# A change to a kernel

A Trainium2 kernel in raw Bass. Each change is traced through the code before it is run; then its result is given, and at the end why.

## The inputs

From the reference program:

~~~python
kernel_name = 'mk_adj_resnorm_d2_adj_r2_edbdba'
_drawn_inputs = setup_inputs
def setup_inputs(seed: int=0):
    np.random.seed(seed)
    _w = jnp.asarray
    def _rec_inputs():
        import jax
        import jax.numpy as jnp
        _gk = jax.random.key(seed)
        x = -0.0005207 + 1.001 * jax.random.normal(jax.random.fold_in(_gk, 1), (8192, 128), jnp.float32)
        _a = jax.random.bernoulli(jax.random.fold_in(_gk, 2), 0.000488281, (8192, 8192))
        _a = jnp.logical_or(_a, jnp.swapaxes(_a, -1, -2))
        _a = jnp.logical_or(_a, jnp.eye(8192, dtype=bool))
        adj = _a.astype(jnp.int32)
        return (x, adj)
    x, adj = _rec_inputs()
    def _L0_gnn_setup():
        import jax, jax.numpy as jnp
        import numpy as np
        ALPHA = 0.2
        MASK_VAL = -9000000000000000.0
        key = jax.random.key(seed)
        k1, k2, k3, k4 = jax.random.split(key, 4)
        N, Fin, Fout = (4096, 128, 128)
        h = jax.random.normal(k1, (N, Fin), dtype=jnp.float32)
        adj = jax.random.randint(k2, (N, N), 0, 2, dtype=jnp.int32)
        W = jax.random.normal(k3, (Fin, Fout), dtype=jnp.float32) * 0.06
        a = jax.random.normal(k4, (2 * Fout, 1), dtype=jnp.float32) * 0.06
        return {'h': h, 'adj': adj, 'W': W, 'a': a}
    _L0_gnn_all = _L0_gnn_setup()
    _L0_gnn_in = {k: v for k, v in _L0_gnn_all.items() if k in ('W', 'a')}
    del _L0_gnn_all
    def _L1_gnn_setup():
        import jax, jax.numpy as jnp
        import numpy as np
        N = 8192
        F_IN = 128
        F_OUT = 128
        key = jax.random.key(seed)
        k1, k2, k3 = jax.random.split(key, 3)
        x = jax.random.normal(k1, (N, F_IN), dtype=jnp.float32)
        adj = jax.random.randint(k2, (N, N), 0, 2, dtype=jnp.int32)
        stdv = np.sqrt(6.0 / (2 * F_IN + F_OUT)).astype(np.float32)
        weight = jax.random.uniform(k3, (2 * F_IN, F_OUT), dtype=jnp.float32, minval=-stdv, maxval=stdv)
        bias = jnp.zeros((F_OUT,), dtype=jnp.float32)
        return {'x': x, 'adj': adj, 'weight': weight, 'bias': bias}
    _L1_gnn_all = _L1_gnn_setup()
    _L1_gnn_in = {k: v for k, v in _L1_gnn_all.items() if k in ('weight', 'bias')}
    del _L1_gnn_all
    return {'x': x, 'adj': adj, 'L0_gnn_W': _L0_gnn_in['W'], 'L0_gnn_a': _L0_gnn_in['a'], 'L1_gnn_weight': _L1_gnn_in['weight'], 'L1_gnn_bias': _L1_gnn_in['bias']}
def setup_inputs(seed=0):
    import zlib
    import numpy as np
    out = dict(_drawn_inputs(seed))
    spreads = {'L1_gnn_bias': (0.0, 0.1)}
    factors = {}
    for name, (base, spread) in spreads.items():
        noise = np.random.default_rng([zlib.crc32(name.encode()), seed]).standard_normal(out[name].shape)
        drawn = base * np.exp(spread * noise) if base else spread * noise
        out[name] = jnp.asarray(drawn.astype(out[name].dtype))
    for name, factor in factors.items():
        out[name] = (out[name] * factor).astype(out[name].dtype)
    return out
~~~

## The kernel

This version passes the check below. Parts that the changes do not touch are left out, as marked.

~~~python
from contextlib import ExitStack
import concourse.bass as bass
from concourse import mybir
ALU = mybir.AluOpType
ACT = mybir.ActivationFunctionType
AX = mybir.AxisListType
F32 = mybir.dt.float32
BF16 = mybir.dt.bfloat16
F16 = mybir.dt.float16
F8 = mybir.dt.float8e4
U16 = mybir.dt.uint16
U8 = mybir.dt.uint8
I32 = mybir.dt.int32
P = 128
BITS = 16
WPT = P // BITS
TPG = 2
GROUP = TPG * P
PAIR = 2
TILES = PAIR * TPG
ROWS = TILES * P
WPR = ROWS // BITS
UNIT = 16
HALF = 8
MASK_SLOTS = 8
EDGE_SLOTS = 4
EDGES = 0x4040
BIG = 2.0 ** 88
X_SCALE = 2.0 ** 11
# ... lines 30 to 34 left out
RING_1 = 4
EPS = 1e-5
ALPHA = 0.2
def adj_resnorm_kernel(nc, x, adj, w0, a0, w1, b1, consts, out):
    N, F = x.shape
    NG = N // GROUP
    NJ = N // P
# ... lines 42 to 48 stand in the diff
    WPU = UNIT * WPR
    NR = N // ROWS
# ... lines 51 to 57 stand in the diff
            return ctx.enter_context(nc.sbuf_tensor(name, shape, dt))
        def sem(name):
            return ctx.enter_context(nc.semaphore(name))
        words = sb("words", [P, NG, NJ * WPR // PAIR], U16)
        factors = sb("factors", [P, 2, NJ, PITCH], F16)
        adj_space = sb("adj_space", [P, N], I32)
        edge_ring = sb("edge_ring", [P, EDGE_SLOTS, UNIT, P], U16)
        level_ring = sb("level_ring", [P, MASK_SLOTS, HALF, P], U16)
# ... lines 66 to 69 left out
        one = sb("one", [P, 24], F32)
        mean_row = sb("mean_row", [P, FD], F32)
        part_sums = sb("part_sums", [P, TPG, ROW], F32)
# ... lines 73 to 79 stand in the diff
        x_sums = sb("x_sums", [P, NX], F32)
        wide_flag = sb("wide_flag", [P, 1], I32)
        top_low = sb("top_low", [P, 4], F32)
        wide_one = sb("wide_one", [P, 8], F32)
        ident = consts_sb[:, 0:P]
        s_col, t_col, t_big, e_col, f_col, u_col, v_col, y_col, uy_col, vy_col, e_den, f_den = \
            (cols[:, k, :] for k in range(12))
# ... lines 87 to 93 stand in the diff
        exp_in = part_sums[:, :, 0:F]
        wh = words[:, NG // 2:, :].rearrange("p g w -> p (g w)").bitcast(F32)[:, 0:NJ * F]\
            .rearrange("p (j f) -> p j f", f=F)
        early = words[:, 2:NG // 2, :].rearrange("p g w -> p (g w)").bitcast(F32)
        sizes, at, early_of = dict(product=3 * UNIT * F, wq=F + 2, w_turn=P, a_sb=2,
# ... lines 99 to 105 left out
        x_t = product[:, 2, 0:2 * XB, :].rearrange("p (k j) f -> p k (j f)", k=2)
        wq, w_turn, a_sb, s_turn, sum_xb = (early_of[n] for n in ("wq", "w_turn", "a_sb", "s_turn", "sum_xb"))
# ... lines 108 to 120 stand in the diff
        consts_in, w0_in, a0_in, w1_in, bias_in = (sem(n) for n in "consts_in w0_in a0_in w1_in bias_in".split())
# ... lines 122 to 131 stand in the diff
        mean_made, mean_ok, one_row_ok = (sem(n) for n in "mean_made mean_ok one_row_ok".split())
        t_top_ok, t_max_ok, wh_one_ok, wh_max_ok = (sem(n) for n in "t_top_ok t_max_ok wh_one_ok wh_max_ok".split())
        neg_ok, y_ok_col, uy_ok, exp_cols_ok, t_big_ok = (sem(n) for n in "neg_ok y_col_ok uy_ok exp_cols_ok t_big_ok".split())
        guard_ok, inv_ok, scale_ok, den_ok, den_hi_ok = (sem(n) for n in "guard_ok inv_ok scale_ok den_ok den_hi_ok".split())
        ef_ok, product_ok, high_ok, e_low_ok, f_low_ok = (
            sem(n) for n in "ef_ok product_ok high_ok e_low_ok f_low_ok".split())
# ... lines 138 to 163 stand in the diff
        s_rows = s_dram[0:NJ, :].rearrange("(g j) p -> g (j p)", g=NG)
        t_row_dram = s_dram[NJ:2 * NJ, :].rearrange("j p -> (j p)")
# ... lines 166 to 183 left out
        def _(sp):
# ... lines 185 to 226 left out
            for k in range(NJ // HALF):
                sp.wait_ge(mask_used, 8 * (NG - 1) + k + 1 + MASK_SLOTS)
                if k == NJ // HALF - 2:
                    load_x(NG - 1)
                    store_x1(NG - 2)
# ... lines 232 to 238 stand in the diff
                sp.wait_ge(w_max, i + 1)
                sp.dma_start(adj_all, adj_rows[i]).then_inc(w_adj_in, 16)
                sp.wait_ge(w_y, i + 1)
                sp.dma_start(rows_x[:, 0, :], x_tile[i]).then_inc(w_x_in, 16)
            with sp.If(wide > 0):
                for k in range(NJ // HALF):
                    sp.wait_ge(parts_in[k], 16)
# ... lines 246 to 248 left out
                sp.sem_inc(w_stored, 32)
                sp.dma_start(t_all, t_row_dram.partition_broadcast(P)).then_inc(w_t_in, 16)
                sp.dma_start(wh_all, wh_dram.rearrange("(j p) f -> p j f", p=P)).then_inc(w_wh_in, 16)
                with sp.Fori(0, NJ) as i:
                    wide_loads(i)
                    sp.wait_ge(w_x1, i + 1)
                    sp.dma_start(x1_tile[i], rows_y[:, 0, :]).then_inc(w_stored, 16)
# ... lines 256 to 276 stand in the diff
            def load_adj(n, c, first=False):
                if not first:
                    pool.wait_ge(packed, UPG * (n - 1) + c + 1)
                    pool.sem_inc(adj_free, 1)
                pool.dma_start(adj_ring[:, c, :, :], adj_tiles[n, :, :, c * COLS:(c + 1) * COLS]).then_inc(adj_in[c], 16)
            pool.memset(minus_half, -0.5).then_inc(half_ok, 1)
# ... lines 283 to 296 left out
            def loads(n, cs):
# ... lines 298 to 315 left out
        def _(act):
# ... lines 317 to 339 left out
            def scores(g, slot, h, first=False):
                if not (first and h < MASK_SLOTS):
                    act.wait_ge(mask_used, 8 * g + h + 1)
                    act.sem_inc(slot_free, 1)
                for j in range(HALF):
                    a = act.activation(level_bytes[:, h % MASK_SLOTS, j, :], s_row[:, slot, :], ACT.Relu,
# ... lines 346 to 366 stand in the diff
                act.wait_ge(s_row_in[slot], 16 * loads)
                for h in range(8):
                    scores(g, slot, h)
                    if second and h == UPG + 1:
# ... lines 371 to 378 stand in the diff
                        copy_words(*next_words[h // 2])
                    if h == 6:
                        exponential(g - 1)
            for c in range(UPG):
# ... lines 383 to 395 left out
                if c == 0:
                    act.wait_ge(uy_ok, 2)
                    act.activation(u_col, uy_col, ACT.Exp).then_inc(exp_cols_ok, 1)
                    act.activation(v_col, vy_col, ACT.Exp).then_inc(exp_cols_ok, 1)
# ... lines 400 to 402 left out
            with act.Fori(2, NR - 1) as n:
                group(PAIR * n, 0, n + 1, {1: (n, 3), 3: (n + 1, 0)})
                group(PAIR * n + 1, 1, n + 1, {1: (n + 1, 1), 3: (n + 1, 2)})
# ... lines 406 to 412 stand in the diff
                with act.Fori(0, NJ) as i:
# ... lines 414 to 417 left out
                    for q in range(NX):
                        act.wait_ge(w_turned, NX * i + q + 1)
                        act.wait_ge(w_sum, NX * i + q + 1)
                        act.activation(prob_t[q % 2], turn_ps[q % 2][:, :], ACT.Copy).then_inc(w_copied, 1)
                    act.wait_ge(w_elu_in, i + 1)
# ... lines 423 to 447 stand in the diff
            pe.sem_inc(mask1_used, RING_1)
            pe.wait_ge(consts_in, 16)
            pe.wait_ge(w0_in, 16)
            pe.transpose(turn_ps[0][:, 0:P], wq[:, 0:F], ident).then_inc(w0_turned, 1)
# ... lines 452 to 500 left out
            def multiply(g, h, factors_in=False, first=False, pack_chunk=None):
                pe.wait_ge(mask_ok, 8 * g + h + 1)
                pe.sem_inc(masks_there, 1)
                for a in range(2 * TPG):
                    b, neg = a // 2, a % 2
# ... lines 506 to 518 stand in the diff
                        if a == 2 * TPG - 1 and j == HALF - 1:
                            m.then_inc(mask_used, 1)
                        if pack_chunk is not None and j % 2:
# ... lines 522 to 524 left out
            def group(g, packs):
                for c in range(UPG):
                    for h in (2 * c, 2 * c + 1):
                        n, pack_chunk = packs.get(c, (0, None)) if h % 2 else (0, None)
                        if pack_chunk is not None:
# ... lines 530 to 535 stand in the diff
                for h in (2 * c, 2 * c + 1):
# ... lines 537 to 545 left out
            with pe.If(is_wide(pe) > 0):
# ... lines 547 to 556 left out
                with pe.Fori(0, NJ) as i:
                    pe.wait_ge(w_exp, 2 * i + 2)
                    pe.wait_ge(w_hidden, i + 1)
                    for q in range(NX):
                        wide_turn(i, q)
                        pe.wait_ge(w_copied, NX * i + q + 3)
                        for j in range(XB):
                            m = pe.matmul(acc[0][:, 0:F], prob_t[q % 2][:, j * P:(j + 1) * P], wh_all[:, XB * q + j, :],
                                          start=(q == 0 and j == 0), stop=(q == NX - 1 and j == XB - 1))
# ... lines 566 to 629 stand in the diff
                weight = 2.0 ** (TILES * (a + 2 * e)) / F8_ONE
                if i:
                    dve.wait_ge(pack_w_ok, i)
                    dve.scalar_tensor_tensor(out=pack_w[:, 0, :], in0=digit, scalar=weight, in1=pack_w[:, 0, :],
                                             op0=ALU.mult, op1=ALU.add).then_inc(pack_w_ok, 1)
# ... lines 635 to 696 left out
            def unpack(n, q, c, ring, slot):
                src = row_words[:, n, c * WPU:(c + 1) * WPU].rearrange("p (j w) -> p j w", j=UNIT)
                for b in range(TPG):
                    for a in range(2):
                        k = TILES * a + TPG * q + b
                        at = b * (P // 2) + a * WPR
                        to = ring[:, slot, :, at:at + WPR]
                        if k < 7:
                            d = dve.tensor_scalar(to, src, 6 - k, EDGES, ALU.logical_shift_left, ALU.bitwise_and)
                        else:
                            d = dve.tensor_scalar(to, src, k - 6, EDGES, ALU.logical_shift_right, ALU.bitwise_and)
                return d
# ... lines 709 to 719 left out
            dve.tensor_scalar(y_col, s_col, t_max, None, ALU.add).then_inc(y_ok_col, 1)
# ... lines 721 to 726 stand in the diff
            dve.wait_ge(den_hi_ok, 2)
            for k, den in enumerate((e_den, f_den)):
                dve.tensor_tensor(factors[:, k, :, ROW - 1], den, factors[:, k, :, F], ALU.subtract)\
# ... lines 730 to 762 left out
            def low_of(n, done):
                c, k = n // 2, n % 2
                js = slice(c * UNIT, (c + 1) * UNIT)
                dve.wait_ge(high_ok, n + 1)
                dve.tensor_tensor(factors[:, k, js, FD:FD + F], product[:, n % 3, :, :], factors[:, k, js, 0:F],
# ... lines 768 to 783 stand in the diff
                dve.tensor_tensor(nd, nd, row_sums[:, :, FD:ROW], ALU.add).then_inc(nd_ok, 1)
            def fill_empty(g):
                dve.wait_ge(flag_ok, g + 1)
# ... lines 787 to 797 left out
            def elu_and_residual(g, first=False):
                dve.wait_ge(exp_ok, g + 1)
                dve.scalar_tensor_tensor(out=hidden, in0=hidden, scalar=0.0, in1=exp_in, op0=ALU.max, op1=ALU.add)\
                    .then_inc(elu_ok, 1)
                dve.wait_ge(elu_ok, g + 1)
                dve.wait_ge(rows_in, 16 * (g + 1))
                if not first:
# ... lines 805 to 815 stand in the diff
                dve.tensor_scalar(flag, row_sums[:, :, F], 0.0, None, ALU.is_equal).then_inc(flag_ok, 1)
# ... lines 817 to 842 stand in the diff
                if 1 in joins:
# ... lines 844 to 869 left out
            with dve.Fori(2, NR - 1) as n:
                group(n, 0, {0: (n + 1, 0), 3: (n + 1, 1)})
# ... lines 872 to 911 stand in the diff
            fill_empty(NG - 1)
# ... lines 913 to 919 stand in the diff
                STEPS = 18
# ... lines 921 to 952 left out
                dve.bn_stats(stats[:, 0, :], rows_y[:, 0, :]).then_inc(w_stats, 1)
                dve.wait_ge(ones_ok, 1)
                dve.wait_ge(w_stats, i + 1)
                dve.bn_aggr(mv[:, 0, :], stats[:, 0, :]).then_inc(w_mv, TPG)
                dve.wait_ge(w_rstd, TPG * (i + 1))
                dve.tensor_scalar(rows_y[:, 0, :], rows_y[:, 0, :], mv[:, 0, 0:1], rstd[:, 0:1],
# ... lines 959 to 965 stand in the diff
                dve.wait_ge(w_t_in, 16)
                dve.sem_inc(w_hidden, 1)
# ... lines 968 to 990 stand in the diff
    from concourse import mybir as _mybir
# ... lines 992 to 1007 left out
~~~

## The check

Each version is built for the chip and then run in the instruction-level simulator with its race detector on. The run must end, and the outputs must be finite and agree with the reference within bounds. A version can fail by a data race, a semaphore race, a deadlock, NaN or inf, wrong values, a read of memory that it has not written, or a refusal by the build. The simulator fills memory that was never written with NaN and refuses most reads of bytes that still belong to an earlier tile.

## Change 1, to the kernel above

~~~diff
--- before.py
+++ after.py
@@ -42,7 +42,9 @@
     UPG = NJ // UNIT
     FD = F + 1
     ROW = 2 * FD
-    PITCH = ROW + (-ROW) % 8
+    WIDE_ROW = ROW + 1
+    PITCH = WIDE_ROW + (-WIDE_ROW) % 8
+    PARTS = 2 * F
     XB = 4
     NX = NJ // XB
     COLS = UNIT * P
@@ -51,7 +53,7 @@
     s_dram = nc.dram_tensor("s_and_t", [2 * NJ, P], F32, kind="Internal").ap()
     wh_dram = nc.dram_tensor("wh_rows", [N, F], F32, kind="Internal").ap()
     x1_dram = nc.dram_tensor("x1_rows", [N, F], F32, kind="Internal").ap()
-    parts_dram = nc.dram_tensor("x1_parts", [N, ROW], F16, kind="Internal").ap()
+    parts_dram = nc.dram_tensor("x1_parts", [N, PARTS], F16, kind="Internal").ap()
     ctx = ExitStack()
     with ctx:
         def sb(name, shape, dt):
@@ -73,7 +75,7 @@
         row_sums = sb("row_sums", [P, TPG, ROW], F32)
         rows_x = sb("rows_x", [P, TPG, F], F32)
         rows_y = sb("rows_y", [P, TPG, F], F32)
-        parts = sb("parts", [P, TPG, ROW], F16)
+        parts = sb("parts", [P, TPG, PARTS], F16)
         stats = sb("stats", [P, TPG, 6], F32)
         mv = sb("mv", [P, TPG, 2], F32)
         wh_top = sb("wh_top", [P, NX], F32)
@@ -87,7 +89,8 @@
         t_max, _, wh_max, wh_one, neg_t, neg_ft, inv_wh, scale_e, ones, sum_x = (one[:, k:k + 1] for k in range(10))
         t_max, t_spread = top_low[:, 2:3], wide_one[:, 7:8]
         half_max, row_max, neg_max, half_sum, row_sum = (wide_one[:, a:b] for a, b in ((0, 2), (2, 3), (3, 4), (4, 6), (6, 7)))
-        minus_half, inv_den, flag, var_eps, rstd, minus_mean, shift = (one[:, k:k + 2] for k in range(10, 24, 2))
+        minus_half, inv_den, flag, var_eps, rstd, pos_edges = (one[:, k:k + 2] for k in range(10, 22, 2))
+        degree, inv_degree = y_col, uy_col
         nd = row_sums[:, :, 0:FD]
         hidden = row_sums[:, :, 0:F]
         scaled = row_sums[:, :, FD:FD + F]
@@ -108,13 +111,15 @@
         adj_ring = adj_space[:, :].bitcast(U8).rearrange("p (s t c) -> p s t c", s=ADJ_SLOTS, t=TILES)
         joined = adj_space[:, :].rearrange("p (s t c) -> p s t c", s=ADJ_SLOTS, t=TILES)
         row_words = words[:, :, :].rearrange("p (n q) w -> p n (q w)", q=PAIR)
-        ring_1 = adj_space[:, :].bitcast(U16)[:, 0:RING_1 * UNIT * P]\
-            .rearrange("p (s j r) -> p s j r", s=RING_1, j=UNIT)
+        ring_1 = adj_space[:, :].bitcast(U16).rearrange("p (s j r) -> p s j r", s=RING_1, j=UNIT)
         ring_1_bytes = ring_1.bitcast(F8)
         late = edge_ring[:, 0, :, :].rearrange("p j r -> p (j r)").bitcast(F32)
         w1_sb = late[:, 0:2 * F].rearrange("p (k o) -> p k o", k=2)
         bias_row = late[:, 2 * F:3 * F]
-        turned = level_ring[:, 0, :, :].rearrange("p j r -> p (j r)").bitcast(F32)[:, 0:2 * TPG * P]
+        last = level_ring[:, :, :, :].rearrange("p s j r -> p (s j r)").bitcast(F32)
+        x1_turned, sums_turned = (last[:, k * TILES * P:(k + 1) * TILES * P] for k in range(2))
+        x1_in, y_ring = (last[:, k * 2 * TILES * F:(k + 1) * 2 * TILES * F].rearrange("p (s b f) -> p s b f", s=2, b=TILES)
+                         for k in (1, 2))
         acc = [ctx.enter_context(nc.psum_tensor(f"acc{k}", [P, 512], F32)) for k in range(2 * TPG)]
         pack_ps = [ctx.enter_context(nc.psum_tensor(f"pack_ps{k}", [P, 512], F32)) for k in range(2)]
         turn_ps = [ctx.enter_context(nc.psum_tensor(f"turn_ps{k}", [P, 512], F32)) for k in range(2)]
@@ -122,10 +127,10 @@
         x_in_sem = [sem(f"x_in{k}") for k in range(NX // 2)]
         adj_in = [sem(f"adj_in{c}") for c in range(ADJ_SLOTS)]
         s_row_in = [sem("s_row_in0"), sem("s_row_in1")]
-        rows_in, rows1_in = sem("rows_in"), sem("rows1_in")
+        rows_in, rows1_in = sem("rows_in"), [sem("rows1_in0"), sem("rows1_in1")]
         parts_in = [sem(f"parts_in{k}") for k in range(NJ // HALF)]
         s_out, x1_out, parts_out, y_out = (sem(n) for n in "s_out x1_out parts_out y_out".split())
-        pack_w_ok, ones_ok, half_ok, tail_ok = (sem(n) for n in "pack_w_ok ones_ok half_ok tail_ok".split())
+        pack_w_ok, ones_ok, half_ok = (sem(n) for n in "pack_w_ok ones_ok half_ok".split())
         w0_turned, w_turn_ok, wa_made, wa_ok = (sem(n) for n in "w0_turned w_turn_ok wa_made wa_ok".split())
         x_turned, x_t_ok, wh_made, wh_ok, top_ok = (sem(n) for n in "x_turned x_t_ok wh_made wh_ok top_ok".split())
         s_turned, s_turn_ok, sum_x_ok, sum_xb_ok = (sem(n) for n in "s_turned s_turn_ok sum_x_ok sum_xb_ok".split())
@@ -138,26 +143,27 @@
         joined_tiles, joined_ok, packed, words_ok, unpacked = (sem(n) for n in "joined_tiles joined_ok packed words_ok unpacked".split())
         score_ok, mask_ok, mask_used, acc_done, neg_ready = (sem(n) for n in "score_ok mask_ok mask_used acc_done neg_ready".split())
         slot_free, masks_there, sums_read, adj_free = (sem(n) for n in "slot_free masks_there sums_read adj_free".split())
-        pos_copied, neg_added, nd_ok, flag_ok, full_ok, inv_den_ok, hidden_ok, exp_in_ok, exp_ok, elu_ok = (
-            sem(n) for n in "pos_copied neg_added nd_ok flag_ok full_ok inv_den_ok hidden_ok exp_in_ok exp_ok elu_ok".split())
-        y_ok, stats_ok, mv_ok, var_ok, rstd_ok, minus_ok, shift_ok, x1_ok, high_part, low_part = (
-            sem(n) for n in "y_ok stats_ok mv_ok var_ok rstd_ok minus_ok shift_ok x1_ok high_part low_part".split())
-        fill_ok, relu_ok, scaled_ok = sem("fill_ok"), sem("relu_ok"), sem("scaled_ok")
+        pos_scaled, neg_added, nd_ok, flag_ok, full_ok, inv_den_ok, hidden_ok, exp_in_ok, exp_ok, elu_ok = (
+            sem(n) for n in "pos_scaled neg_added nd_ok flag_ok full_ok inv_den_ok hidden_ok exp_in_ok exp_ok elu_ok".split())
+        y_ok, stats_ok, mv_ok, var_ok, rstd_ok, x1_ok, high_part, low_part = (
+            sem(n) for n in "y_ok stats_ok mv_ok var_ok rstd_ok x1_ok high_part low_part".split())
         (low_ok, spread_ok, wide_ok, wh_saved, wh_out, w_t_in, w_wh_in, w_adj_in, w_x_in, w_stored, w_parts_in, w_step,
          w_max, w_exp, w_turned, w_copied, w_sum, w_hidden, w_elu_in, w_elu, w_y, w_stats, w_mv, w_var, w_rstd, w_x1, w_high,
          w_low, w_masks) = (sem(n) for n in (
             "low_ok spread_ok wide_ok wh_saved wh_out w_t_in w_wh_in w_adj_in w_x_in w_stored w_parts_in w_step "
             "w_max w_exp w_turned w_copied w_sum w_hidden w_elu_in w_elu w_y w_stats w_mv w_var w_rstd w_x1 w_high "
             "w_low w_masks").split())
-        mask1_ok, mask1_used, acc1_done, copied1, nd1_ok, inv1_ok, mean1_ok, turned1, turned1_ok, proj1_ok, xb1_ok = (
-            sem(n) for n in ("mask1_ok mask1_used acc1_done copied1 nd1_ok inv1_ok mean1_ok turned1 turned1_ok "
-                             "proj1_ok xb1_ok").split())
+        mask1_ok, mask1_used, sum_copied, inv1_ok, turned1, turned1_ok, proj_x_ok, proj1_ok, biased, xb1_ok = (
+            sem(n) for n in ("mask1_ok mask1_used sum_copied inv1_ok turned1 turned1_ok proj_x_ok "
+                             "proj1_ok biased xb1_ok").split())
+        edge_col_ok, degree_ok = sem("edge_col_ok"), sem("degree_ok")
         y1_ok, stats1_ok, mv1_ok, var1_ok, rstd1_ok, out_ok = (
             sem(n) for n in "y1_ok stats1_ok mv1_ok var1_ok rstd1_ok out_ok".split())
         x_tiles = x.rearrange("(j p) f -> p j f", p=P)
         adj_tiles = adj.rearrange("(n t p) c -> n p t c", n=NR, t=TILES)
         out_rows = out.rearrange("(g b p) f -> g p b f", g=NG, p=P)
         x_rows = x.rearrange("(g b p) f -> g p b f", g=NG, p=P)
+        x1_blocks = x1_dram.rearrange("(n b p) f -> n p b f", n=NR, p=P)
         x1_rows = x1_dram.rearrange("(g b p) f -> g p b f", g=NG, p=P)
         parts_rows = parts_dram.rearrange("(g b p) f -> g p b f", g=NG, p=P)
         parts_tiles = parts_dram.rearrange("(j p) f -> p j f", p=P)
@@ -232,7 +238,7 @@
                 if k == NJ // HALF - 1:
                     store_x1(NG - 1)
                 sp.wait_ge(parts_out, 16 * GPH * (k + 1))
-                sp.dma_start(factors[:, 0, HALF * k:HALF * (k + 1), 0:ROW], parts_tiles[:, HALF * k:HALF * (k + 1), :])\
+                sp.dma_start(factors[:, 0, HALF * k:HALF * (k + 1), 0:PARTS], parts_tiles[:, HALF * k:HALF * (k + 1), :])\
                     .then_inc(parts_in[k], 16)
             sp.wait_ge(x1_out, 16 * NG)
             def wide_loads(i):
@@ -256,21 +262,26 @@
                     sp.wait_ge(w_low, i + 1)
                     sp.dma_start(parts_tile[i], parts[:, 0, :]).then_inc(w_stored, 16)
                 sp.wait_ge(w_stored, 32 * (NJ + 1))
-                sp.dma_start(factors[:, 0, :, 0:ROW], parts_tiles).then_inc(w_parts_in, 16)
-            def rows_1(g):
-                sp.dma_start(rows_x[:, :, :], x1_rows[g]).then_inc(rows1_in, 16)
-            def store_1(g):
-                sp.wait_ge(out_ok, TPG * (g + 1))
-                sp.dma_start(out_rows[g], rows_y[:, :, :]).then_inc(y_out, 16)
-            rows_1(0)
+                sp.dma_start(factors[:, 0, :, 0:PARTS], parts_tiles).then_inc(w_parts_in, 16)
+            def rows_1(n, slot, first=False):
+                if not first:
+                    sp.wait_ge(turned1, n - 1)
+                    sp.wait_ge(biased, n - 1)
+                sp.dma_start(x1_in[:, slot, :, :], x1_blocks[n]).then_inc(rows1_in[slot], 16)
+            def store_1(n, slot):
+                for q in range(PAIR):
+                    sp.wait_ge(out_ok, TPG * (PAIR * n + q + 1))
+                    sp.dma_start(out_rows[PAIR * n + q], y_ring[:, slot, TPG * q:TPG * (q + 1), :]).then_inc(y_out, 16)
+            rows_1(0, 0, True)
+            rows_1(1, 1, True)
             sp.dma_start(w1_sb, w1.rearrange("(k f) o -> f k o", k=2)).then_inc(w1_in, 16)
             sp.dma_start(bias_row, b1.partition_broadcast(P)).then_inc(bias_in, 16)
-            with sp.Fori(1, NG) as g:
-                sp.wait_ge(turned1, g)
-                sp.wait_ge(xb1_ok, g)
-                rows_1(g)
-                store_1(g - 1)
-            store_1(NG - 1)
+            with sp.Fori(1, NR // 2) as m:
+                for slot in range(2):
+                    rows_1(2 * m + slot, slot)
+                    store_1(2 * m + slot - 2, slot)
+            store_1(NR - 2, 0)
+            store_1(NR - 1, 1)
             sp.wait_ge(y_out, 16 * NG)
         @block.gpsimd
         def _(pool):
@@ -346,21 +357,12 @@
                                        bias=t_big[:, h * HALF + j:h * HALF + j + 1], scale=-BIG,
                                        saturate=False)
                 a.then_inc(score_ok, 1)
-            def copy_positive(g, first=False):
-                if not first:
-                    act.wait_ge(elu_ok, g)
-                for b in range(TPG):
-                    act.wait_ge(acc_done, 3 * g + 2 * b + 1)
-                    act.activation(part_sums[:, b, :], acc[2 * b][:, 0:ROW], ACT.Copy,
-                                   scale=u_col[:, bass.ds(TPG * g + b, 1)]).then_inc(pos_copied, 1)
             def exponential(g):
                 act.wait_ge(exp_in_ok, g + 1)
                 act.activation(exp_in, exp_in, ACT.Exp).then_inc(exp_ok, 1)
             def high_parts(g, first=False):
                 act.wait_ge(x1_ok, TPG * (g + 1))
-                if first:
-                    act.wait_ge(tail_ok, 2)
-                else:
+                if not first:
                     act.wait_ge(parts_out, 16 * g)
                 act.activation(parts[:, :, 0:F], rows_y[:, :, :], ACT.Copy, scale=X_SCALE).then_inc(high_part, 1)
             def group(g, slot, loads, next_words, before_last=None, second=False):
@@ -371,8 +373,6 @@
                         act.wait_ge(wh_saved, 1)
                         act.wait_ge(e_low_ok, UPG)
                         act.wait_ge(f_low_ok, UPG)
-                    if h == 2:
-                        copy_positive(g - 1, second)
                     if h == UPG and not second:
                         high_parts(g - 2, before_last)
                     if h % 2 and h // 2 in next_words:
@@ -406,7 +406,6 @@
             group(NG - 2, 0, NR, {1: (NR - 1, 3)})
             group(NG - 1, 1, NR, {})
             high_parts(NG - 2)
-            copy_positive(NG - 1)
             exponential(NG - 1)
             high_parts(NG - 1)
             with act.If(is_wide(act) > 0):
@@ -423,25 +422,25 @@
                     act.activation(mean_row[:, 0:F], mean_row[:, 0:F], ACT.Exp).then_inc(w_elu, 1)
                     act.wait_ge(w_x1, i + 1)
                     act.activation(parts[:, 0, 0:F], rows_y[:, 0, :], ACT.Copy, scale=X_SCALE).then_inc(w_high, 1)
-            def copy_sums(g, first=False):
-                if first:
-                    act.wait_ge(elu_ok, NG)
-                else:
-                    act.wait_ge(nd1_ok, g)
-                act.wait_ge(acc1_done, g + 1)
-                act.activation(part_sums[:, 0, :], acc[0][:, 0:ROW], ACT.Copy).then_inc(copied1, 1)
-                act.wait_ge(mask1_used, UPG * (g + 1) + RING_1)
-                act.activation(part_sums[:, 1, :], acc[1][:, 0:ROW], ACT.Copy).then_inc(copied1, 1)
-            def copy_turned_1(g, first=False):
-                act.wait_ge(turned1, g + 1)
+            def copy_turned_1(n, first=False):
+                act.wait_ge(turned1, n + 1)
                 if not first:
-                    act.wait_ge(proj1_ok, g)
-                act.activation(turned, turn_ps[0][:, :], ACT.Copy).then_inc(turned1_ok, 1)
-            copy_sums(0, True)
-            copy_turned_1(0, True)
-            with act.Fori(1, NG) as g:
-                copy_sums(g)
-                copy_turned_1(g)
+                    act.wait_ge(proj_x_ok, n)
+                act.activation(x1_turned, turn_ps[0][:, :], ACT.Copy).then_inc(turned1_ok, 1)
+            def copy_sums(n, slot, first=False):
+                act.wait_ge(mask1_used, UPG * (n + 1) + RING_1)
+                if not first:
+                    act.wait_ge(proj1_ok, PAIR * n)
+                for q in range(PAIR):
+                    cs = slice(q * GROUP, (q + 1) * GROUP)
+                    act.activation(sums_turned[:, cs], pack_ps[slot][:, cs], ACT.Copy).then_inc(sum_copied, 1)
+            for n in range(2):
+                copy_turned_1(n, n == 0)
+                copy_sums(n, n, n == 0)
+            with act.Fori(1, NR // 2) as m:
+                for slot in range(2):
+                    copy_turned_1(2 * m + slot)
+                    copy_sums(2 * m + slot, slot)
         @block.tensor
         def _(pe):
             pe.sem_inc(mask_used, MASK_SLOTS)
@@ -506,13 +505,13 @@
                     if factors_in and a < 2:
                         pe.wait_ge((e_low_ok, f_low_ok)[neg], h // 2 + 1)
                     if h == 0 and not first:
-                        pe.wait_ge(neg_added if neg else pos_copied, TPG * (g - 1) + b + 1)
+                        pe.wait_ge(neg_added if neg else pos_scaled, TPG * (g - 1) + b + 1)
                         pe.sem_inc(sums_read, 1)
                     for j in range(HALF):
                         jj = h * HALF + j
                         mask = level_bytes[:, h % MASK_SLOTS, j, b * P:(b + 1) * P] if neg else \
                             edge_bytes[:, (h // 2) % EDGE_SLOTS, (h % 2) * HALF + j, b * P:(b + 1) * P]
-                        m = pe.matmul(acc[a][:, 0:ROW], mask, factors[:, neg, jj, 0:ROW],
+                        m = pe.matmul(acc[a][:, 0:WIDE_ROW], mask, factors[:, neg, jj, 0:WIDE_ROW],
                                       start=(jj == 0), stop=(jj == NJ - 1))
                         if h == 7 and a < 2 * TPG - 1 and j == HALF - 1:
                             m.then_inc(acc_done, 1)
@@ -530,6 +529,7 @@
                             packable(n, pack_chunk)
                         multiply(g, h, pack_chunk=pack_chunk)
             pe.wait_ge(den_hi_ok, 4)
+            pe.wait_ge(edge_col_ok, 1)
             for c in range(UPG):
                 if c < UPG - 1:
                     pack_bits(c + 1)
@@ -566,64 +566,70 @@
                         m.then_inc(w_sum, 1)
                 pe.wait_ge(w_parts_in, 16)
                 pe.wait_ge(w_masks, UPG)
-            def multiply_1(g, c, first=False):
-                pe.wait_ge(mask1_ok, UPG * g + c + 1)
+            def multiply_1(n, slot, c, first=False):
+                if c == 0 and not first:
+                    pe.wait_ge(sum_copied, PAIR * (n - 1))
+                    pe.sem_inc(sums_read, 1)
+                pe.wait_ge(mask1_ok, UPG * n + c + 1)
                 pe.sem_inc(masks_there, 1)
-                for b in range(TPG):
-                    if c == 0 and first:
-                        pe.wait_ge(neg_added if b else pos_copied, TPG * (NG - 1) + 1)
-                    elif c == 0:
-                        pe.wait_ge(copied1, TPG * (g - 1) + b + 1)
-                        pe.sem_inc(sums_read, 1)
-                    for j in range(UNIT):
-                        jj = c * UNIT + j
-                        if first and b == 0 and j % HALF == 0:
-                            pe.wait_ge(parts_in[jj // HALF], 16)
-                        m = pe.matmul(acc[b][:, 0:ROW], ring_1_bytes[:, c, j, b * P:(b + 1) * P], factors[:, 0, jj, 0:ROW],
-                                      start=(jj == 0), stop=(jj == NJ - 1))
-                    if c == UPG - 1 and b == 0:
-                        m.then_inc(acc1_done, 1)
+                for j in range(UNIT):
+                    jj = c * UNIT + j
+                    if first and j % HALF == 0 and slot == 0:
+                        pe.wait_ge(parts_in[jj // HALF], 16)
+                    for part in range(2):
+                        m = pe.matmul(pack_ps[slot][:, :], factors[:, 0, jj, part * F:(part + 1) * F],
+                                      ring_1_bytes[:, c, j, :], start=(jj == 0 and part == 0),
+                                      stop=(jj == NJ - 1 and part == 1))
                 m.then_inc(mask1_used, 1)
-            def turn_rows(g, first=False):
-                pe.wait_ge(mean1_ok, TPG * (g + 1))
-                pe.wait_ge(rows1_in, 16 * (g + 1))
+            def turn_rows(n, slot, loads, first=False):
+                pe.wait_ge(rows1_in[slot], 16 * loads)
                 if not first:
-                    pe.wait_ge(turned1_ok, g)
-                for k, rows in enumerate((hidden, rows_x)):
-                    for b in range(TPG):
-                        m = pe.transpose(turn_ps[0][:, (TPG * k + b) * P:(TPG * k + b + 1) * P], rows[:, b, :], ident)
+                    pe.wait_ge(turned1_ok, n)
+                for b in range(TILES):
+                    m = pe.transpose(turn_ps[0][:, b * P:(b + 1) * P], x1_in[:, slot, b, :], ident)
                 m.then_inc(turned1, 1)
-            def project(g, first=False):
-                pe.wait_ge(turned1_ok, g + 1)
+            def project_x(n, first=False):
+                pe.wait_ge(turned1_ok, n + 1)
                 if first:
                     pe.wait_ge(w1_in, 16)
                 else:
-                    pe.wait_ge(y1_ok, g)
-                for b in range(TPG):
-                    for k in range(2):
-                        m = pe.matmul(turn_ps[1][:, b * F:(b + 1) * F],
-                                      turned[:, (TPG * k + b) * P:(TPG * k + b + 1) * P], w1_sb[:, k, :],
-                                      start=(k == 0), stop=(k == 1))
-                m.then_inc(proj1_ok, 1)
-            def group_1(g, first=False, second=False):
+                    pe.wait_ge(xb1_ok, n)
+                for b in range(TILES):
+                    m = pe.matmul(turn_ps[1][:, b * F:(b + 1) * F], x1_turned[:, b * P:(b + 1) * P], w1_sb[:, 1, :],
+                                  start=True, stop=True)
+                m.then_inc(proj_x_ok, 1)
+            def project_sums(n, first=False):
+                if first:
+                    pe.wait_ge(neg_added, TPG * NG)
+                else:
+                    pe.wait_ge(y1_ok, PAIR * n)
+                for q in range(PAIR):
+                    pe.wait_ge(sum_copied, PAIR * n + q + 1)
+                    for b in range(TPG):
+                        m = pe.matmul(acc[q][:, b * F:(b + 1) * F],
+                                      sums_turned[:, (TPG * q + b) * P:(TPG * q + b + 1) * P], w1_sb[:, 0, :],
+                                      start=True, stop=True)
+                    m.then_inc(proj1_ok, 1)
+            def block_1(n, slot, loads, first=False, second=False):
                 for c in range(UPG):
-                    multiply_1(g, c, first)
+                    multiply_1(n, slot, c, first or second)
                     if c == 0 and not first:
-                        turn_rows(g - 1, second)
-                    if c == 1 and not first:
-                        project(g - 1, second)
-            group_1(0, first=True)
-            group_1(1, second=True)
-            with pe.Fori(2, NG) as g:
-                group_1(g)
-            turn_rows(NG - 1)
-            project(NG - 1)
+                        project_sums(n - 1, second)
+                    if c == 1:
+                        turn_rows(n, slot, loads, first)
+                    if c == 2:
+                        project_x(n, first)
+            pe.wait_ge(words_ok, UPG * NR)
+            block_1(0, 0, 1, first=True)
+            block_1(1, 1, 1, second=True)
+            with pe.Fori(1, NR // 2) as m:
+                for slot in range(2):
+                    block_1(2 * m + slot, slot, m + 1)
+            project_sums(NR - 1)
         @block.vector
         def _(dve):
             dve.memset(ones, 1.0).then_inc(ones_ok, 1)
             dve.memset(mean_row[:, F:FD], 1.0).then_inc(one_row_ok, 1)
-            dve.memset(parts[:, :, F:FD], 1.0).then_inc(tail_ok, 1)
-            dve.memset(parts[:, :, ROW - 1:ROW], 0.0).then_inc(tail_ok, 1)
             dve.wait_ge(consts_in, 16)
             for i, (a, e) in enumerate(((0, 0), (0, 1), (1, 0), (1, 1))):
                 digit = ident.rearrange("p (a w e) -> p a w e", a=2, e=2)[:, a, :, e]
@@ -721,6 +727,7 @@
             dve.wait_ge(den_ok, 2)
             for k, den in enumerate((e_den, f_den)):
                 dve.tensor_copy(factors[:, k, :, F], den).then_inc(den_hi_ok, 1)
+            dve.memset(factors[:, :, :, ROW:WIDE_ROW], 1.0).then_inc(edge_col_ok, 1)
             dve.wait_ge(y_ok_col, 1)
             dve.tensor_scalar(uy_col, y_col, 1.0 - ALPHA, 0.0, ALU.mult, ALU.min).then_inc(uy_ok, 1)
             dve.tensor_scalar(vy_col, y_col, ALPHA - 1.0, 0.0, ALU.mult, ALU.min).then_inc(uy_ok, 1)
@@ -768,16 +775,25 @@
                                   ALU.subtract)\
                     .then_inc(done, 1)
             def add_negative(g, first=False):
-                if not first:
+                if first:
+                    dve.wait_ge(exp_cols_ok, 4)
+                else:
                     dve.wait_ge(y_ok, g)
                 for b in range(TPG):
-                    dve.wait_ge(pos_copied, TPG * g + b + 1)
+                    tile = bass.ds(TPG * g + b, 1)
+                    dve.wait_ge(acc_done, 3 * g + 2 * b + 1)
+                    dve.tensor_copy(pos_edges[:, b:b + 1], acc[2 * b][:, ROW:WIDE_ROW])
+                    dve.tensor_scalar(part_sums[:, b, :], acc[2 * b][:, 0:ROW], u_col[:, tile], None, ALU.mult)\
+                        .then_inc(pos_scaled, 1)
                     if b == 0:
                         dve.wait_ge(acc_done, 3 * g + 2)
                     else:
                         dve.wait_ge(mask_used, 8 * (g + 1) + MASK_SLOTS)
+                    dve.wait_ge(pos_scaled, TPG * g + b + 1)
+                    dve.tensor_tensor(degree[:, tile], acc[2 * b + 1][:, ROW:WIDE_ROW], pos_edges[:, b:b + 1], ALU.add)\
+                        .then_inc(degree_ok, 1)
                     dve.scalar_tensor_tensor(out=row_sums[:, b, :], in0=acc[2 * b + 1][:, 0:ROW],
-                                             scalar=v_col[:, bass.ds(TPG * g + b, 1)], in1=part_sums[:, b, :],
+                                             scalar=v_col[:, tile], in1=part_sums[:, b, :],
                                              op0=ALU.mult, op1=ALU.add).then_inc(neg_added, 1)
             def add_low_sums(g):
                 dve.wait_ge(neg_added, TPG * (g + 1))
@@ -805,11 +821,11 @@
                     dve.wait_ge(x1_out, 16 * g)
                 dve.scalar_tensor_tensor(out=rows_y[:, :, :], in0=hidden, scalar=-1.0, in1=rows_x[:, :, :],
                                          op0=ALU.add, op1=ALU.add).then_inc(y_ok, 1)
-                statistics(g, stats_ok)
+                statistics(g, rows_y, y_ok, stats_ok)
                 aggregate(g, stats_ok, mv_ok)
             def low_parts(g):
                 dve.wait_ge(high_part, g + 1)
-                dve.scalar_tensor_tensor(out=parts[:, :, FD:FD + F], in0=rows_y[:, :, :], scalar=X_SCALE,
+                dve.scalar_tensor_tensor(out=parts[:, :, F:PARTS], in0=rows_y[:, :, :], scalar=X_SCALE,
                                          in1=parts[:, :, 0:F], op0=ALU.mult, op1=ALU.subtract).then_inc(low_part, 1)
             def find_empty(g):
                 dve.wait_ge(nd_ok, g + 1)
@@ -817,26 +833,26 @@
             def invert_sum(g):
                 dve.wait_ge(full_ok, g + 1)
                 dve.reciprocal(inv_den, row_sums[:, :, F]).then_inc(inv_den_ok, 1)
-            def statistics(g, stats_sem, rows_ok=None):
-                dve.wait_ge(y_ok if rows_ok is None else rows_ok, g + 1)
+            def statistics(g, rows, rows_ok, stats_sem):
+                dve.wait_ge(rows_ok, g + 1)
                 for b in range(TPG):
-                    d = dve.bn_stats(stats[:, b, :], rows_y[:, b, :])
+                    d = dve.bn_stats(stats[:, b, :], rows[:, b, :])
                 d.then_inc(stats_sem, 1)
             def aggregate(g, stats_sem, mv_sem):
                 dve.wait_ge(ones_ok, 1)
                 dve.wait_ge(stats_sem, g + 1)
                 for b in range(TPG):
                     dve.bn_aggr(mv[:, b, :], stats[:, b, :]).then_inc(mv_sem, 1)
-            def normalise(g, rstd_sem, done):
+            def normalise(g, rows, rstd_sem, done):
                 dve.wait_ge(rstd_sem, TPG * (g + 1))
                 for b in range(TPG):
-                    dve.tensor_scalar(rows_y[:, b, :], rows_y[:, b, :], mv[:, b, 0:1], rstd[:, b:b + 1],
+                    dve.tensor_scalar(rows[:, b, :], rows[:, b, :], mv[:, b, 0:1], rstd[:, b:b + 1],
                                       ALU.subtract, ALU.mult).then_inc(done, 1)
             def group(n, q, joins, second=False, third=False):
                 g = PAIR * n + q
                 masks(n, q, 0)
                 if not second:
-                    normalise(g - 2, rstd_ok, x1_ok)
+                    normalise(g - 2, rows_y, rstd_ok, x1_ok)
                 if 0 in joins:
                     join(*joins[0])
                 masks(n, q, 1, "sums", second)
@@ -872,40 +888,52 @@
                 group(n, 1, {0: (n + 1, 2), 3: (n + 1, 3)})
             group(NR - 1, 0, {})
             group(NR - 1, 1, {})
-            normalise(NG - 2, rstd_ok, x1_ok)
+            normalise(NG - 2, rows_y, rstd_ok, x1_ok)
             low_parts(NG - 2)
-            def masks_1(n, q, c):
-                dve.wait_ge(mask1_used, UPG * (PAIR * n + q) + c + 1)
-                unpack(n, q, c, ring_1, c).then_inc(mask1_ok, 1)
-            def means_1(g, first=False):
-                dve.wait_ge(copied1, TPG * (g + 1))
-                if not first:
-                    dve.wait_ge(turned1, g)
-                dve.tensor_tensor(nd, part_sums[:, :, 0:FD], part_sums[:, :, FD:ROW], ALU.add).then_inc(nd1_ok, 1)
-                dve.wait_ge(nd1_ok, g + 1)
-                dve.reciprocal(inv_den, row_sums[:, :, F]).then_inc(inv1_ok, 1)
-                dve.wait_ge(inv1_ok, g + 1)
-                for b in range(TPG):
-                    dve.tensor_scalar(hidden[:, b, :], hidden[:, b, :], inv_den[:, b:b + 1], 1.0 / X_SCALE,
-                                      ALU.mult, ALU.mult).then_inc(mean1_ok, 1)
-            def add_bias(g, first=False):
-                dve.wait_ge(rows1_in, 16 * (g + 1))
+            def unpack_1(n, c):
+                src = row_words[:, n, c * WPU:(c + 1) * WPU].rearrange("p (j w) -> p j w", j=UNIT)
+                for t in range(TILES):
+                    for a in range(2):
+                        k = TILES * a + t
+                        at = t * (P // 2) + a * WPR
+                        to = ring_1[:, c, :, at:at + WPR]
+                        if k < 7:
+                            d = dve.tensor_scalar(to, src, 6 - k, EDGES, ALU.logical_shift_left, ALU.bitwise_and)
+                        else:
+                            d = dve.tensor_scalar(to, src, k - 6, EDGES, ALU.logical_shift_right, ALU.bitwise_and)
+                return d
+            def masks_1(n, c):
+                dve.wait_ge(mask1_used, UPG * n + c + 1)
+                unpack_1(n, c).then_inc(mask1_ok, 1)
+            def add_x(n, slot, loads, first=False, second=False):
+                dve.wait_ge(rows1_in[slot], 16 * loads)
                 if first:
                     dve.wait_ge(bias_in, 16)
-                else:
-                    dve.wait_ge(y_out, 16 * g)
-                dve.tensor_tensor(rows_y[:, :, :], rows_x[:, :, :], bias_row[:, :].unsqueeze(1).to_broadcast([P, TPG, F]),
-                                  ALU.add).then_inc(xb1_ok, 1)
-            def output_1(g):
-                dve.wait_ge(xb1_ok, g + 1)
+                elif not second:
+                    dve.wait_ge(y_out, 16 * PAIR * (n - 1))
+                y = y_ring[:, slot, :, :]
+                dve.tensor_tensor(y, x1_in[:, slot, :, :], bias_row.unsqueeze(1).to_broadcast([P, TILES, F]),
+                                  ALU.add).then_inc(biased, 1)
+                dve.wait_ge(biased, n + 1)
+                dve.wait_ge(proj_x_ok, n + 1)
+                dve.tensor_tensor(y, turn_ps[1][:, :].rearrange("p (b f) -> p b f", b=TILES), y, ALU.add)\
+                    .then_inc(xb1_ok, 1)
+            def output_1(n, q, slot):
+                g = PAIR * n + q
+                rows = y_ring[:, slot, TPG * q:TPG * (q + 1), :]
+                dve.wait_ge(xb1_ok, n + 1)
                 dve.wait_ge(proj1_ok, g + 1)
-                dve.tensor_tensor(rows_y[:, :, :], turn_ps[1][:, 0:TPG * F].rearrange("p (b f) -> p b f", b=TPG),
-                                  rows_y[:, :, :], ALU.add).then_inc(y1_ok, 1)
-                statistics(g, stats1_ok, y1_ok)
+                for b in range(TPG):
+                    d = dve.scalar_tensor_tensor(out=rows[:, b, :], in0=acc[q][:, b * F:(b + 1) * F],
+                                                 scalar=inv_degree[:, bass.ds(TPG * g + b, 1)], in1=rows[:, b, :],
+                                                 op0=ALU.mult, op1=ALU.add)
+                d.then_inc(y1_ok, 1)
+                statistics(g, rows, y1_ok, stats1_ok)
                 aggregate(g, stats1_ok, mv1_ok)
-                normalise(g, rstd1_ok, out_ok)
+            def normalise_1(n, q, slot):
+                normalise(PAIR * n + q, y_ring[:, slot, TPG * q:TPG * (q + 1), :], rstd1_ok, out_ok)
             for c in range(UPG):
-                masks_1(0, 0, c)
+                masks_1(0, c)
             add_negative(NG - 1)
             add_low_sums(NG - 1)
             find_empty(NG - 1)
@@ -913,7 +941,7 @@
             invert_sum(NG - 1)
             divide(NG - 1)
             elu_and_residual(NG - 1)
-            normalise(NG - 1, rstd_ok, x1_ok)
+            normalise(NG - 1, rows_y, rstd_ok, x1_ok)
             low_parts(NG - 1)
             def wide_tile(i):
                 steps = [0]
@@ -959,7 +987,7 @@
                                   ALU.subtract, ALU.mult).then_inc(w_x1, 1)
                 dve.wait_ge(w_x1, i + 1)
                 dve.wait_ge(w_high, i + 1)
-                dve.scalar_tensor_tensor(out=parts[:, 0, FD:FD + F], in0=rows_y[:, 0, :], scalar=X_SCALE,
+                dve.scalar_tensor_tensor(out=parts[:, 0, F:PARTS], in0=rows_y[:, 0, :], scalar=X_SCALE,
                                          in1=parts[:, 0, 0:F], op0=ALU.mult, op1=ALU.subtract).then_inc(w_low, 1)
                 assert steps[0] == STEPS
             with dve.If(is_wide(dve) > 0):
@@ -968,23 +996,32 @@
                 with dve.Fori(0, NJ) as i:
                     wide_tile(i)
                 for c in range(UPG):
-                    unpack(0, 0, c, ring_1, c).then_inc(w_masks, 1)
-            dve.wait_ge(x1_out, 16 * NG)
-            def group_1(n, q, first=False):
-                g = PAIR * n + q
+                    unpack_1(0, c).then_inc(w_masks, 1)
+            dve.wait_ge(degree_ok, TPG * NG)
+            dve.reciprocal(inv_degree, degree).then_inc(inv1_ok, 1)
+            dve.wait_ge(inv1_ok, 1)
+            dve.tensor_scalar(inv_degree, inv_degree, 1.0 / X_SCALE, None, ALU.mult).then_inc(inv1_ok, 1)
+            dve.wait_ge(inv1_ok, 2)
+            def block_1(n, slot, loads, first=False, second=False):
                 for c in range(UPG):
-                    if c == UPG // 2:
-                        means_1(g - 1, first)
-                        add_bias(g - 1, first)
-                    masks_1(n, q, c)
-                output_1(g - 1)
-            group_1(0, 1, first=True)
-            with dve.Fori(1, NR) as n:
-                group_1(n, 0)
-                group_1(n, 1)
-            means_1(NG - 1)
-            add_bias(NG - 1)
-            output_1(NG - 1)
+                    masks_1(n, c)
+                    if c == 2:
+                        add_x(n - 1, 1 - slot, loads, first, second)
+                output_1(n - 1, 0, 1 - slot)
+                normalise_1(n - 1, 0, 1 - slot)
+                output_1(n - 1, 1, 1 - slot)
+                normalise_1(n - 1, 1, 1 - slot)
+            block_1(1, 1, 1, first=True)
+            block_1(2, 0, 1, second=True)
+            block_1(3, 1, 2)
+            with dve.Fori(2, NR // 2) as m:
+                block_1(2 * m, 0, m)
+                block_1(2 * m + 1, 1, m + 1)
+            add_x(NR - 1, 1, NR // 2)
+            output_1(NR - 1, 0, 1)
+            normalise_1(NR - 1, 0, 1)
+            output_1(NR - 1, 1, 1)
+            normalise_1(NR - 1, 1, 1)
 def kernel(x, adj, L0_gnn_W, L0_gnn_a, L1_gnn_weight, L1_gnn_bias):
     import numpy as _np
     import concourse.bacc as _bacc
~~~

### Trace

1. The hunks, in the diff's order.
   - Constants: WIDE_ROW=259, PITCH, PARTS=256. `parts_dram` and `parts` lose two columns.
   - Aliases: `pos_edges` at one[:,20:22]; `degree`=y_col, `inv_degree`=uy_col.
   - `ring_1` spans all of `adj_space`; `last` views `level_ring` as x1_turned, sums_turned, x1_in and y_ring.
   - Semaphores: rows1_in becomes two; several are renamed, added or removed.
   - SP: parts loads narrowed; rows_1/store_1 work on 512-row blocks with two slots, one `y_out`.
   - ACT: copy_positive removed; copy_turned_1/copy_sums per block.
   - PE: acc matmuls 259 wide; layer 1 accumulates in pack_ps, projects into turn_ps[1] and acc.
   - DVE: memset of column 258; add_negative scales the positive sums and gathers the degree; unpack_1, add_x, output_1, normalise_1; new loop order.

2. Shapes. F=128, N=8192, so NG=32, NJ=64, NR=16, UPG=4, ROW=258. PITCH was 264 and 259+5 is again 264. A 259-column fp32 output fits a 512-column bank. `adj_space` is 32768 bytes, so ring_1 is [4,16,256] U16; unpack_1's largest start is 3*64+32=224, and 224+32=256 fits. As F8 that is 512 moving columns, the bank limit. `level_ring` is 4096 F32: x1_turned 0:512, sums_turned 512:1024, x1_in 1024:2048, y_ring 2048:3072. All fit.

3. Who writes column 258 of factors? `dve.memset(factors[:, :, :, ROW:WIDE_ROW], 1.0).then_inc(edge_col_ok, 1)`, and PE executes `pe.wait_ge(edge_col_ok, 1)` before group 0. The later parts loads touch 0:256 only. Closed.

4. add_negative. acc_done gets three increments per group (a=0,1,2). At g=0, b=0 needs 1 then 2; b=1 needs 3 then mask_used 16. Those match the banks read. u_col and v_col come from ACT, and `exp_cols_ok` 4 is awaited on the first trip; two of the increments are printed, the others sit among omitted lines. pos_edges is copied without an increment, but the following tensor_scalar increments pos_scaled and DVE waits on that before the add, so the copy, earlier in the same FIFO, is covered. PE reuses acc[2b] after pos_scaled and acc[2b+1] after neg_added, both behind the degree reads. Is overwriting y_col safe? Its printed reads feed uy_ok, which ACT awaited before u and v. Closed as far as printed.

5. Removal of copy_positive: does PE now wait in a cycle? At h=0 it waits for pos_scaled from add_negative(g-1), on the same engine that already owed neg_added at h=0, a=1. No new direction of waiting appears.

6. ring_1 now overlays all adj slots. DVE writes it after group(NR-1,1), whose masks read words of row block 15; those words exist only after packing. The wait inside masks is omitted. pack_ps is guarded from copy_words by `pe.wait_ge(words_ok, UPG * NR)`, 64 for four chunks in each of 16 blocks; copy_words' increment is also omitted.

7. Layer 1 on PE, by trips. Block 0: mask1_ok 1..4, parts_in per half. Block 1: project_sums(0) waits neg_added 64, then sum_copied 1 and 2. Block 2 writes pack_ps[0] after sum_copied ≥2, exactly block 0's two copies. Block 15 needs 28, block 13's copies. project_x(n) waits xb1_ok n, so turn_ps[1] is free. project_sums(n) waits y1_ok 2n, so both acc banks are free. Starting slices b=0 and b=1 in one bank is harmless: by the Trainium skill's PSUM page, `first_mm` clears bits and not data, and each slice is a single matmul. Closed.

8. ACT: copy_sums(n) needs mask1_used 4(n+1)+4 and proj1_ok 2n. project_sums(n-1) is issued in block n after chunk 0, before the last chunk. No cycle. x1_turned is rewritten after proj_x_ok n. Closed.

9. x1_in. The first loads follow SP's x1_out 512 wait, itself behind the last layer 0 masks. rows_1(n) waits turned1 and biased at n-1, so both readers of block n-2 are done. Loads: block 2 needs 32 on rows1_in[0]; add_x(15,1,8) needs 128 on rows1_in[1], the eighth load. Each slot has its own semaphore, so one load is in flight per semaphore. Closed.

10. y_ring reuse. add_x(n) does `dve.wait_ge(y_out, 16 * PAIR * (n - 1))`, and both slots' stores do `.then_inc(y_out, 16)`. Can stores newer than the awaited ones already be counting? For add_x(2) the threshold is 32, meant to be the two stores of block 0. DVE order: block_1(2) runs add_x(1), output_1(1,·), normalise_1(1,·), bringing out_ok to 4; only then does block_1(3) reach add_x(2).

11. SP in the meantime, m=1: slot 0 does rows_1(2), then store_1(0,0), issuing two stores after out_ok 1 and 2. Slot 1 does rows_1(3), needing turned1≥2 and biased≥2, both met without add_x(2). Then store_1(1,1) needs out_ok 3 and 4, also met before add_x(2). SP never waits y_out between stores. So up to four stores, worth 64, can be outstanding when DVE waits for 32.

12. Does anything order block 0's completion before block 1's stores are issued? rows_1 and out_ok speak of compute and loads only. Being on one SP queue does not help: the Trainium skill's DMA page says completion is not FIFO per issuing engine, and that two in-flight DMAs sharing a semaphore can satisfy a wait before the earlier has landed. So block 1's increments can meet the 32 while a block 0 store is still reading y_ring slot 0, which add_x(2) then overwrites. In the middle, add_x(8) waits 224 while block 7's stores can push towards 256. The old code waited 16*g in add_bias(g) with exactly g stores issued, so it needed every increment. The final 512 on SP is likewise complete.

13. Remaining places. inv_degree follows degree_ok 64 and is chained by inv1_ok 1 and 2. stats and mv are reused by one engine after normalise. No fault is evident.

14. The find is the shared y_out: a wait at a partial total, with later stores unordered against it, from add_x(2) onward. The ordering is missing on every schedule; the overwrite of live y_ring bytes is its consequence and only possible. The expected failure is a semaphore race on y_out.

Verdict before the run: it fails with a semaphore race (chance of passing: 12 in 100).

### Result

The version failed with a semaphore race.

~~~text
SemaphoreRace: DVE (I-7205) waits for semaphore $133 y_out >= 32, which can be met by SP (I-288) (incremented it to 16), SP (I-298) (incremented it to 32) and also by SP (I-319) (incremented it to 48), SP (I-329) (incremented it to 64): on hardware the wait may pass after either.
~~~

## Trying a fix

Steps 10 to 12 found it: the DVE wait `y_out >= 32` is add_x(2)'s. SP I-288 and I-298 fit block 0's stores, I-319 and I-329 block 1's. A completion count per y_ring slot is needed; serialising the stores would drop the change's two-slot overlap.

~~~diff
--- before.py
+++ after.py
@@ -130,5 +130,6 @@
         rows_in, rows1_in = sem("rows_in"), [sem("rows1_in0"), sem("rows1_in1")]
         parts_in = [sem(f"parts_in{k}") for k in range(NJ // HALF)]
-        s_out, x1_out, parts_out, y_out = (sem(n) for n in "s_out x1_out parts_out y_out".split())
+        s_out, x1_out, parts_out = (sem(n) for n in "s_out x1_out parts_out".split())
+        y_out = [sem("y_out0"), sem("y_out1")]
         pack_w_ok, ones_ok, half_ok = (sem(n) for n in "pack_w_ok ones_ok half_ok".split())
         w0_turned, w_turn_ok, wa_made, wa_ok = (sem(n) for n in "w0_turned w_turn_ok wa_made wa_ok".split())
@@ -272,5 +273,5 @@
                 for q in range(PAIR):
                     sp.wait_ge(out_ok, TPG * (PAIR * n + q + 1))
-                    sp.dma_start(out_rows[PAIR * n + q], y_ring[:, slot, TPG * q:TPG * (q + 1), :]).then_inc(y_out, 16)
+                    sp.dma_start(out_rows[PAIR * n + q], y_ring[:, slot, TPG * q:TPG * (q + 1), :]).then_inc(y_out[slot], 16)
             rows_1(0, 0, True)
             rows_1(1, 1, True)
@@ -283,5 +284,6 @@
             store_1(NR - 2, 0)
             store_1(NR - 1, 1)
-            sp.wait_ge(y_out, 16 * NG)
+            for slot in range(2):
+                sp.wait_ge(y_out[slot], 16 * NG // 2)
         @block.gpsimd
         def _(pool):
@@ -911,5 +913,5 @@
                     dve.wait_ge(bias_in, 16)
                 elif not second:
-                    dve.wait_ge(y_out, 16 * PAIR * (n - 1))
+                    dve.wait_ge(y_out[slot], 16 * PAIR * (loads - 1))
                 y = y_ring[:, slot, :, :]
                 dve.tensor_tensor(y, x1_in[:, slot, :, :], bias_row.unsqueeze(1).to_broadcast([P, TILES, F]),
~~~

add_x(2) waits for 32 on slot 0, add_x(3) for 32 on slot 1, and add_x(15) for 224 on slot 1. Each counts every earlier store of its slot; the next store there needs `out_ok` from after that wait. SP's last waits are 256 on each slot. One semaphore is added, fewer than the change removed. The main risk is a later fault that the early stop hid, perhaps in the left-out lines. Chance of passing: 83 in 100.

The patched version passed the check.

The run confirms that a semaphore per slot removes the race on `y_out`, and that no second fault stood behind it in the simulator; the patched version was not run on a chip. The patch cures the fault: each wait now counts all the stores issued so far on its slot. It gives up nothing of the change, since stores of the two slots may still overlap.

## Why change 1 failed

The deciding rule is that, of DMA increments on one semaphore, one which a wait for at least a count does not count is safe only when it is ordered after that wait or after the increments counted; the message shows a wait that breaks it, and the Trainium skill's DMA page gives the reason: on a shared semaphore, a later DMA in flight can fill the count meant for an earlier one. Before the change, the next store needed `out_ok` from an `output_1` after the wait in `add_bias`. On a chip, `add_x` could overwrite rows still being stored (not run).

The trace in hindsight. The verdict before the run was right, and steps 10 to 12 decided it. Steps 10 and 11 miscount `out_ok`: each group adds TPG = 2, so block 1 brings it to 8 and not 4, block 0's stores wait for 2 and 4 and not 1 and 2, and block 1's wait for 6 and 8 and not 3 and 4. The order they argue from is unchanged, so the finding stands. Step 9 holds: the patched version keeps its two load semaphores. Steps 4 and 6 rested partly on left-out lines, the other increments of `exp_cols_ok` and `words_ok`; the patched version leaves those lines unchanged and passes in the simulator.

To carry over. For each wait for at least a count, find the increments of that semaphore that it does not count, and ask of each: is it ordered after the wait, or after the increments that the wait counts? A single buffer that becomes a ring of slots with one shared semaphore is a place where neither may hold any longer.
